# A change to a kernel

A Trainium2 kernel in Tile. Each change is traced through the code before it is run; then its result is given, and at the end why.

## The inputs

From the reference program:

~~~python
kernel_name = 'mk_adj_ffn_d2_adj_256_076f19'
~~~

The reference program's inputs, by name, type and shape:

~~~text
x: float32 [2708, 256]
adj: float32 [2708, 2708]
L0_gnn_weight: float32 [256, 256]
L0_gnn_conv_weight1: float32 [256, 1]
L0_gnn_conv_weight2: float32 [256, 1]
L0_gnn_bias: float32 [256]
L0_ffn_ln1_w: float32 [256]
L0_ffn_ln2_w: float32 [256]
L0_ffn_wq: float32 [256, 256]
L0_ffn_wk: float32 [128, 256]
L0_ffn_wv: float32 [128, 256]
L0_ffn_wo: float32 [256, 256]
L0_ffn_router_w: float32 [8, 256]
L0_ffn_w1: float32 [8, 682, 256]
L0_ffn_w2: float32 [8, 256, 682]
L0_ffn_w3: float32 [8, 682, 256]
L1_gnn_W: float32 [256, 256]
L1_gnn_b: float32 [256]
L1_gnn_S: float32 [512]
L1_ffn_router_w: float32 [8, 256]
L1_ffn_w1: float32 [8, 682, 256]
L1_ffn_w2: float32 [8, 256, 682]
L1_ffn_w3: float32 [8, 682, 256]
~~~

## The kernel

This version passes the check below. Parts that the changes do not touch are left out, as marked.

~~~python
from contextlib import ExitStack
import numpy as np
import concourse.bass as bass
import concourse.tile as tile
from concourse import mybir
from concourse._compat import with_exitstack
from concourse.masks import make_causal_mask, make_identity
F32 = mybir.dt.float32
# ... lines 9 to 14 stand in the diff
C = 256
KC = C // P
NT = (N + P - 1) // P
GW = 512
GROUPS = [(c, min(GW, N - c)) for c in range(0, N, GW)]
NH, NKV, HD = 4, 2, 64
NREP = NH // NKV
# ... lines 22 to 51 stand in the diff
    for i, w in enumerate((w_gnn0, w_gnn1)):
        wt = const.tile([P, KC, C], F32, name=f"wg{i}")
        nc.scalar.dma_start(out=wt, in_=w.rearrange("(k p) c -> p k c", p=P))
        wg.append(wt)
    brow = const.tile([P, 2, C], F32, name="brow")
    nc.scalar.dma_start(out=brow.rearrange("p a c -> p (a c)"), in_=bias_rows.to_broadcast([P, 2 * C]))
    rw = []
    for i, w in enumerate((r0, r1)):
        wt = const.tile([P, KC, NE], F32, name=f"rw{i}")
        nc.scalar.dma_start(out=wt, in_=w.rearrange("(k p) e -> p k e", p=P))
        rw.append(wt)
    ident = const.tile([P, P], F32, name="ident")
    make_identity(nc, ident)
    offdiag = const.tile([P, P], F32, name="offdiag")
    nc.vector.tensor_scalar(offdiag, ident, -1.0, 1.0, ALU.mult, ALU.add)
    mhalf = const.tile([P, 1], F32, name="mhalf")
    nc.gpsimd.memset(mhalf, -0.5)
# ... lines 69 to 74 stand in the diff
        rs = small.tile([P, 1], F32, tag="prs", name="prs")
        nc.gpsimd.tensor_tensor(out=rs[:r], in0=v[:r], in1=mhalf[:r], op=ALU.pow)
        return rs
    def layernorm(dst, src, r):
        st = small.tile([P, nc.vector.BN_STATS_DIM], F32, tag="st", name="st")
        nc.vector.bn_stats(out=st[:r], in_=src)
        mv = small.tile([P, nc.vector.BN_AGGR_DIM], F32, tag="mv", name="mv")
        nc.vector.bn_aggr(out=mv[:r], in_=st[:r])
        rs = power_mhalf(mv[:r, 1:2], r, 1.0, 1e-5)
        nc.vector.tensor_scalar(dst, src, mv[:r, 0:1], rs[:r], ALU.subtract, ALU.mult)
    def rmsnorm(dst, src, r):
        sq = rowp.tile([P, C], F32, tag="sq", name="sq")
        ss = small.tile([P, 1], F32, tag="ss", name="ss")
        nc.vector.scalar_tensor_tensor(sq[:r], src, 1.0, src, ALU.mult, ALU.mult, accum_out=ss[:r])
        rs = power_mhalf(ss[:r], r, 1.0 / C, 1e-6)
        nc.vector.tensor_scalar(dst, src, rs[:r], None, ALU.mult)
    def transpose_row(dst, src, r, psum, weight=None):
        pt = psum.tile([P, KC, P], F32, tag="tr", name="pt")
        for k in range(KC):
            nc.tensor.transpose(pt[:, k, :r], src[:r, k * P:(k + 1) * P], ident[:r, :r])
        if weight is None:
            nc.scalar.copy(dst, pt[:, :, :r])
        else:
# ... lines 98 to 104 stand in the diff
            keep = s.enter_context(tc.tile_pool(name=f"gkeep{layer}", bufs=1))
            adjp = s.enter_context(tc.tile_pool(name=f"adjp{layer}", bufs=3))
            h = keep.tile([P, NT, C], F32, name=f"h{layer}")
            dst_row = keep.tile([P, N], F32, name=f"dst_row{layer}")
            src_col = keep.tile([P, NT], F32, name=f"src_col{layer}")
            def load_adj(t):
                a = adjp.tile([P, N], F32, tag="adj", name=f"adj{layer}_{t}")
                nc.sync.dma_start(out=a[:rows(t)], in_=adj[t * P:t * P + rows(t), :])
                return a
            ahead = [load_adj(t) for t in range(2)]
            with tc.tile_pool(name=f"gprep{layer}", bufs=1) as prep, \
                    tc.tile_pool(name=f"gps{layer}", bufs=2, space=PSUM) as ps:
                xnT = prep.tile([P, KC, N], F32, name="xnT")
                hT = prep.tile([P, KC, N], F32, name="hT")
                vb = prep.tile([P, KC, P], F32, name="vb")
                for k in range(KC):
                    nc.vector.tensor_copy(vb[:, k, :], vec[:, v_dst + k:v_dst + k + 1].to_broadcast([P, P]))
                for t in range(NT):
                    r = rows(t)
                    xn = rowp.tile([P, C], F32, tag="xn", name="xn")
                    layernorm(xn[:r], X[:r, t, :], r)
                    transpose_row(xnT[:, :, t * P:t * P + r], xn, r, ps)
                psc = ps.tile([P, NT], F32, tag="psc", name="psc", bufs=1)
                for c0, wd in GROUPS:
                    for co in range(KC):
                        ph = ps.tile([P, GW], F32, tag="ph", name="ph")
                        for k in range(KC):
                            nc.tensor.matmul(ph[:, :wd], w[:, k, co * P:(co + 1) * P], xnT[:, k, c0:c0 + wd],
                                             start=(k == 0), stop=(k == KC - 1))
                        if layer == 0:
                            nc.scalar.copy(hT[:, co, c0:c0 + wd], ph[:, :wd])
                        else:
                            nc.scalar.activation(hT[:, co, c0:c0 + wd], ph[:, :wd], AF.Identity,
                                                 bias=vec[:, V_B1 + co:V_B1 + co + 1])
                    for t in range(c0 // P, (c0 + wd + P - 1) // P):
                        r = rows(t)
                        pn = ps.tile([P, C], F32, tag="pn", name="pn", bufs=1)
                        for k in range(KC):
                            nc.tensor.matmul(pn[:r], xnT[:, k, t * P:t * P + r], w[:, k, :],
                                             start=(k == 0), stop=(k == KC - 1))
                        if layer == 0:
                            nc.vector.tensor_copy(h[:r, t, :], pn[:r])
                        else:
                            nc.vector.tensor_tensor(h[:r, t, :], pn[:r], brow[:r, 1, :], ALU.add)
                        for k in range(KC):
                            nc.tensor.matmul(psc[:r, t:t + 1], hT[:, k, t * P:t * P + r],
                                             vec[:, v_src + k:v_src + k + 1],
                                             start=(k == 0), stop=(k == KC - 1))
                    pb = ps.tile([P, GW], F32, tag="pb", name="pb", bufs=1)
                    for k in range(KC):
                        nc.tensor.matmul(pb[:, :wd], vb[:, k, :], hT[:, k, c0:c0 + wd],
                                         start=(k == 0), stop=(k == KC - 1))
                    nc.vector.tensor_copy(dst_row[:, c0:c0 + wd], pb[:, :wd])
                nc.vector.tensor_copy(src_col[:, :NT - 1], psc[:, :NT - 1])
                r = rows(NT - 1)
                nc.vector.tensor_copy(src_col[:r, NT - 1:], psc[:r, NT - 1:])
            with tc.tile_pool(name=f"gwork{layer}", bufs=3) as work, \
                    tc.tile_pool(name=f"gpt{layer}", bufs=4) as ptp, \
                    tc.tile_pool(name=f"gps2{layer}", bufs=3, space=PSUM) as ps, \
                    tc.tile_pool(name=f"gpo{layer}", bufs=2, space=PSUM) as pso:
                def softmax_row(t, a):
                    r = rows(t)
                    u = work.tile([P, N], F32, tag="u", name=f"u{layer}_{t}")
                    nc.scalar.activation(u[:r], dst_row[:r], AF.Identity, bias=src_col[:r, t:t + 1])
                    slope = 0.2 if layer == 0 else 0.01
                    nc.vector.scalar_tensor_tensor(u[:r], u[:r], slope, u[:r], ALU.mult, ALU.max)
                    if layer == 1:
                        nc.vector.tensor_scalar(a[:r], a[:r], 0.0, NEG, ALU.is_equal, ALU.mult)
                        nc.vector.tensor_tensor(a[:r, t * P:t * P + r], a[:r, t * P:t * P + r],
                                                offdiag[:r, :r], ALU.mult)
                    nc.vector.tensor_tensor(u[:r], u[:r], a[:r], ALU.add)
                    nm = small.tile([P, 1], F32, tag="nm", name="nm")
                    nc.vector.tensor_reduce(nm[:r], u[:r], AX.X, ALU.max, negate=True)
                    sm = small.tile([P, 1], F32, tag="sm", name="sm")
                    nc.scalar.activation(u[:r], u[:r], AF.Exp, bias=nm[:r], accum_out=sm[:r])
                    ri = small.tile([P, 1], F32, tag="ri", name="ri")
                    nc.vector.reciprocal(ri[:r], sm[:r])
                    if layer == 1:
                        nc.vector.tensor_scalar(ri[:r], ri[:r], -1.0, None, ALU.mult)
                    return u, ri
                def aggregate(t, u):
                    r = rows(t)
                    po = pso.tile([P, C], F32, tag="po", name="po")
                    def product(j0, pT):
                        for j in range(j0, min(j0 + 4, NT)):
                            nc.tensor.matmul(po[:r], pT[:rows(j), j - j0, :r], h[:rows(j), j, :],
                                             start=(j == 0), stop=(j == NT - 1))
                    last = None
                    for b, j0 in enumerate(range(0, NT, 4)):
                        js = range(j0, min(j0 + 4, NT))
                        pt = ps.tile([P, 4, P], F32, tag="pt", name="pt")
                        pT = ptp.tile([P, 4, P], F32, tag="pT", name="pT")
                        for j in js:
                            nc.tensor.transpose(pt[:rows(j), j - j0, :r], u[:r, j * P:j * P + rows(j)],
                                                ident[:r, :r])
                        full = sum(rows(j) == P for j in js)
                        if b % 2:
                            nc.vector.tensor_copy(pT[:, :full, :r], pt[:, :full, :r])
                        else:
                            nc.scalar.copy(pT[:, :full, :r], pt[:, :full, :r])
                        if full < len(js):
                            q = rows(NT - 1)
                            nc.vector.tensor_copy(pT[:q, full, :r], pt[:q, full, :r])
                        if last is not None:
                            product(*last)
                        last = (j0, pT)
                    product(*last)
                    return po
                def finish(t, po, ri):
                    r = rows(t)
                    xt = X[:r, t, :]
                    if layer == 0:
                        nc.vector.scalar_tensor_tensor(xt, po[:r], ri[:r], xt, ALU.mult, ALU.add)
                        nc.gpsimd.tensor_tensor(out=xt, in0=xt, in1=brow[:r, 0, :], op=ALU.add)
                    else:
                        z = rowp.tile([P, C], F32, tag="z", name="z")
                        nc.vector.tensor_scalar(z[:r], po[:r], ri[:r], 88.0, ALU.mult, ALU.min)
                        nc.scalar.activation(z[:r], z[:r], AF.Exp)
                        nc.vector.tensor_scalar(z[:r], z[:r], 1.0, None, ALU.add)
                        nc.vector.reciprocal(z[:r], z[:r])
                        nc.gpsimd.tensor_tensor(out=xt, in0=xt, in1=z[:r], op=ALU.add)
                nxt = softmax_row(0, ahead[0])
                for t in range(NT):
                    cur = nxt
                    if t + 2 < NT:
                        ahead.append(load_adj(t + 2))
                    if t + 1 < NT:
# ... lines 232 to 238 stand in the diff
            kT = ap.tile([HA, NKV, N], F32, name="kT")
            V = ap.tile([P, NT, NKV, HA], F32, name="V")
            wo_sb = ap.tile([HA, NH, C], F32, name="wo_sb")
            nc.vector.memset(wo_sb[0:1], 0.0)
            nc.scalar.dma_start(out=wo_sb[1:HA], in_=wo.rearrange("(h d) c -> d h c", d=HD))
            ones = ap.tile([1, HA], F32, name="ones")
            nc.vector.memset(ones, 1.0)
            cmask = ap.tile([P, P], F32, name="cmask")
            make_causal_mask(nc, cmask, mask_val=NEG)
            cmaskT = ap.tile([P, P], F32, name="cmaskT")
            nc.gpsimd.memset(cmaskT, 0.0)
            nc.gpsimd.affine_select(out=cmaskT, in_=cmaskT, compare_op=ALU.is_ge, fill=NEG, base=0,
                                    pattern=[[1, P]], channel_multiplier=-1)
            nc.vector.memset(qT[:, NT - 1, :, :], 0.0)
            nc.vector.memset(V[:, :, :, 0:1], 1.0)
            with tc.tile_pool(name="af", bufs=2) as af, \
                    tc.tile_pool(name="afp", bufs=1, space=PSUM) as afp, \
                    tc.tile_pool(name="afs", bufs=3, space=PSUM) as afs:
                tb = af.tile([P, NT, 2 * HD], F32, name="tb", bufs=1)
                nc.scalar.dma_start(out=tb, in_=tab.rearrange("p (t d) -> p t d", t=NT))
                wq_sb = af.tile([P, KC, 2 * C], F32, name="wq_sb", bufs=1)
                nc.scalar.dma_start(out=wq_sb, in_=wqkv.rearrange("(k p) d -> p k d", p=P))
                def front(t):
                    r = rows(t)
                    layernorm(XB[:r, t, :], X[:r, t, :], r)
                    hn = rowp.tile([P, C], F32, tag="xn", name="hn")
                    rmsnorm(hn[:r], XB[:r, t, :], r)
                    hT = af.tile([P, KC, P], F32, tag="hT", name="hTt")
                    transpose_row(hT[:, :, :r], hn, r, afp, V_LN1)
                    pq = afp.tile([P, 2 * C], F32, tag="qkv", name="pq")
                    for k in range(KC):
                        nc.tensor.matmul(pq[:r], hT[:, k, :r], wq_sb[:, k, :],
                                         start=(k == 0), stop=(k == KC - 1))
                    nqk = NH + NKV
                    z = pq[:r, :nqk * HD].rearrange("p (h d) -> p h d", d=HD)
                    half = HD // 2
                    def over(a, b):
                        return tb[:r, t, a:b].unsqueeze(1).to_broadcast([r, nqk, b - a])
                    ra = af.tile([P, nqk, HD], F32, tag="ra", name="ra")
                    rb = af.tile([P, nqk, HD], F32, tag="rb", name="rb")
                    nc.vector.tensor_tensor(ra[:r], z, over(0, HD), ALU.mult)
                    nc.vector.tensor_tensor(rb[:r, :, :half], z[:, :, half:], over(HD, HD + half), ALU.mult)
                    nc.vector.tensor_tensor(rb[:r, :, half:], z[:, :, :half], over(HD + half, 2 * HD), ALU.mult)
                    nc.scalar.copy(V[:r, t, :, 1:], pq[:r, nqk * HD:].rearrange("p (h d) -> p h d", d=HD))
                    qk = af.tile([P, nqk, HA], F32, tag="qk", name="qk")
                    nc.gpsimd.memset(qk[:, :NH, 0:1], 0.0)
                    nc.gpsimd.memset(qk[:, NH:, 0:1], 1.0)
                    nc.gpsimd.tensor_tensor(out=qk[:r, :, 1:], in0=ra[:r], in1=rb[:r], op=ALU.add)
                    pqT = afp.tile([HA, NH, P], F32, tag="pqT", name="pqT")
                    for i in range(NH):
                        nc.tensor.transpose(pqT[:, i, :r], qk[:r, i, :], ident[:r, :r])
                    nc.scalar.copy(qT[:, t, :, :r], pqT[:, :, :r])
                    pkT = afp.tile([HA, NKV, P], F32, tag="pkT", name="pkT")
                    for i in range(NKV):
                        nc.tensor.transpose(pkT[:, i, :r], qk[:r, NH + i, :], ident[:r, :r])
                    nc.scalar.copy(kT[:, :, t * P:t * P + r], pkT[:, :, :r])
                def row_max(t):
                    r = rows(t)
                    end = t * P + r
                    chunks = [(c, min(GW, end - c)) for c in range(0, end, GW)]
                    mx = small.tile([P, NH, len(GROUPS)], F32, tag="mx", name="mx")
                    for i in range(NH):
                        for n, (c0, wd) in enumerate(chunks):
# ... lines 302 to 304 left out
                            if c0 + wd == end:
                                d = sc[:r, wd - r:wd]
                                nc.vector.tensor_tensor(d, d, cmask[:r, :r], ALU.add)
                            nc.vector.tensor_reduce(mx[:r, i, n:n + 1], sc[:r, :wd], AX.X, ALU.max)
                    nm = small.tile([P, NH], F32, tag="nmh", name="nmh")
                    nc.vector.tensor_reduce(nm[:r], mx[:r, :, :len(chunks)], AX.X, ALU.max, negate=True)
                    pm = afp.tile([1, NH, P], F32, tag="pm", name="pm")
                    for i in range(NH):
                        nc.tensor.transpose(pm[:, i, :r], nm[:r, i:i + 1], ident[:r, :r])
                    nc.vector.tensor_copy(qT[0:1, t, :, :r], pm[:, :, :r])
                for t in range(NT):
                    front(t)
                    if t:
                        row_max(t - 1)
                row_max(NT - 1)
            with tc.tile_pool(name="ab", bufs=2) as ab, \
                    tc.tile_pool(name="abe", bufs=4) as abe, \
                    tc.tile_pool(name="abs", bufs=3, space=PSUM) as abs_, \
                    tc.tile_pool(name="abo", bufs=2, space=PSUM) as abo, \
                    tc.tile_pool(name="abm", bufs=1, space=PSUM) as abm:
                W2 = NREP * P
                for t0 in range(0, NT, 2):
                    yT = ab.tile([HA, NKV, 2, NREP, P], F32, tag="yT", name="yT")
                    for g in range(NKV):
                        o = abo.tile([HA, 2 * W2], F32, tag="o", name="o")
                        nb = t0 + 2
                        def value(sb, e):
                            nc.tensor.matmul(o, V[:rows(sb), sb, g, :], e[:rows(sb)],
                                             start=(sb == 0), stop=(sb == nb - 1))
                        last = None
                        for sb in range(nb):
                            r = rows(sb)
                            c0 = W2 if sb == t0 + 1 else 0
                            heads = qT[:, t0 + (sb == t0 + 1):t0 + 2, g * NREP:(g + 1) * NREP, :]
                            st = abs_.tile([P, 2 * W2], F32, tag="st", name="stt")
                            nc.tensor.matmul(st[:r, c0:], kT[:, g, sb * P:sb * P + r], heads,
                                             start=True, stop=True)
                            if sb >= t0:
                                d = st[:r, c0:c0 + W2].rearrange("p (h c) -> p h c", h=NREP)
                                nc.vector.tensor_tensor(
                                    d, d, cmaskT[:r].unsqueeze(1).to_broadcast([r, NREP, P]), ALU.add)
                            e = abe.tile([P, 2 * W2], F32, tag="e", name="e")
                            if c0:
                                nc.gpsimd.memset(e[:r, :c0], 0.0)
                            nc.scalar.activation(e[:r, c0:], st[:r, c0:], AF.Exp, scale=1.0 / HD ** 0.5)
                            if last is not None:
                                value(*last)
                            last = (sb, e)
                        value(*last)
                        osb = ab.tile([HA, 2 * W2], F32, tag="osb", name="osb")
                        nc.scalar.copy(osb, o)
                        ri = ab.tile([1, 2 * W2], F32, tag="rio", name="rio")
                        nc.vector.reciprocal(ri, osb[0:1])
                        bc = abm.tile([HA, 2 * W2], F32, tag="bc", name="bc")
                        nc.tensor.matmul(bc, ones, ri, start=True, stop=True)
                        nc.vector.tensor_tensor(yT[:, g].rearrange("d j h c -> d (j h c)"), osb, bc, ALU.mult)
                    for j in range(2):
                        t = t0 + j
                        r = rows(t)
                        pw = abm.tile([P, C], F32, tag="pw", name="pw", bufs=2)
                        for i in range(NH):
                            nc.tensor.matmul(pw[:r], yT[:, i // NREP, j, i % NREP, :r], wo_sb[:, i, :],
# ... lines 367 to 396 stand in the diff
        nc.vector.reciprocal(sm, sm)
        tt(p, p, over(sm), ALU.mult)
        def best(q):
            top = narrow()
            red(top, q, AX.X, ALU.max)
            at = wide()
            tt(at, q, over(top), ALU.is_equal)
            tt(at, at, revb, ALU.mult)
            first = narrow()
            red(first, at, AX.X, ALU.max)
            hot = wide()
            tt(hot, revb, over(first), ALU.is_equal)
            return top, hot
        p1, hot1 = best(p)
        rest = wide()
        nc.vector.scalar_tensor_tensor(rest, hot1, -2.0, p, ALU.mult, ALU.add)
        p2, hot2 = best(rest)
        den = narrow()
# ... lines 415 to 502 stand in the diff
    c, s = np.cos(f), np.sin(f)
    tab = np.concatenate([c, c, -s, s], axis=1).astype(np.float32)
    return np.ascontiguousarray(tab.reshape(NT, P, 2 * HD).transpose(1, 0, 2).reshape(P, -1))
def kernel(**inputs):
    import concourse.bacc as bacc
    from concourse.bass_utils import run_bass_kernel_spmd
    a = {k: np.asarray(v) for k, v in inputs.items()}
    def col(v):
        return v.reshape(KC, P).T
    S = a["L1_gnn_S"]
    arrays = {
        "x": a["x"],
        "adj": a["adj"],
        "vecs": np.concatenate([
            col(a["L0_gnn_conv_weight1"]), col(a["L0_gnn_conv_weight2"]), col(S[:C]), col(S[C:]),
            col(a["L1_gnn_b"]), col(a["L0_ffn_ln1_w"]), col(a["L0_ffn_ln2_w"])], axis=1),
        "bias_rows": np.concatenate([a["L0_gnn_bias"], a["L1_gnn_b"]])[None, :],
        "tab": _rope_table(),
        "w_gnn0": a["L0_gnn_weight"],
        "w_gnn1": a["L1_gnn_W"].T,
        "wqkv": np.concatenate([a["L0_ffn_wq"], a["L0_ffn_wk"], a["L0_ffn_wv"]], axis=0).T,
# ... lines 524 to 527 left out
    for i in range(2):
        for n in ("w1", "w3"):
# ... lines 530 to 533 left out
    args = {k[3:]: nc.dram_tensor(k, v.shape, mybir.dt.from_np(v.dtype), kind="ExternalInput").ap()
            for k, v in arrays.items()}
    out = nc.dram_tensor("out", (N, C), F32, kind="ExternalOutput").ap()
# ... lines 537 to 540 left out
~~~

## The check

Each version is built for the chip and then run in the instruction-level simulator with its race detector on. The run must end, and the outputs must be finite and agree with the reference within bounds. A version can fail by a data race, a semaphore race, a deadlock, NaN or inf, wrong values, a read of memory that it has not written, or a refusal by the build. The simulator fills memory that was never written with NaN and refuses most reads of bytes that still belong to an earlier tile. Tile gives a tile its slot at its first write; tiles of one tag take their slots in the order in which the code first writes them, while other ready work may be reordered; a deadlock over slots is found when the kernel is built.

## Change 1, to the kernel above

~~~diff
--- before.py
+++ after.py
@@ -9,6 +9,8 @@
 AF = mybir.ActivationFunctionType
 ALU = mybir.AluOpType
 AX = mybir.AxisListType
+I32 = mybir.dt.int32
+PE, SP = mybir.EngineType.PE, mybir.EngineType.SP
 PSUM = bass.MemoryType.PSUM
 P = 128
 N = 2708
@@ -22,30 +24,27 @@
 HA = HD + 1
 NE = 8
 HID = 682
-HP = 114
-NHC = (HID + HP - 1) // HP
+NHC = (HID + P - 1) // P
+HH = HID // 2
+CAP = NT * P
+ROW = 268
+NS = (2 * N + NE * (P - 1)) // P
 NEG = -1e30
 V_C1, V_C2, V_SS, V_SD, V_B1, V_LN1, V_LN2 = range(0, 14, 2)
 def rows(t):
     return min(P, N - t * P)
 def hid_rows(k):
-    return min(HP, HID - k * HP)
+    return min(P, HID - k * P)
 @with_exitstack
 def adj_ffn_kernel(ctx, tc, x, adj, vecs, bias_rows, tab, w_gnn0, w_gnn1, wqkv, wo,
                    r0, r1, w1_0, w3_0, w2_0, w1_1, w3_1, w2_1, out):
     nc = tc.nc
     const = ctx.enter_context(tc.tile_pool(name="const", bufs=1))
     resid = ctx.enter_context(tc.tile_pool(name="resid", bufs=1))
-    wpool = ctx.enter_context(tc.tile_pool(name="wpool", bufs=2))
     small = ctx.enter_context(tc.tile_pool(name="small", bufs=4))
     rowp = ctx.enter_context(tc.tile_pool(name="rowp", bufs=3))
-    X = resid.tile([P, NT, C], F32, name="X")
-    for a in range(0, NT - 1, 7):
-        nc.sync.dma_start(
-            out=X[:, a:a + 7, :],
-            in_=x[a * P:(a + 7) * P, :].rearrange("(t p) c -> p t c", p=P),
-        )
-    nc.sync.dma_start(out=X[:rows(NT - 1), NT - 1, :], in_=x[(NT - 1) * P:, :])
+    XR = resid.tile([P, NT, ROW], F32, name="XR")
+    nc.gpsimd.memset(XR[:, :, C + 1 + NE:], 0.0)
     vec = const.tile([P, 14], F32, name="vec")
     nc.scalar.dma_start(out=vec, in_=vecs)
     wg = []
@@ -69,6 +68,24 @@
     rev = const.tile([P, NE], F32, name="rev")
     nc.gpsimd.iota(rev, pattern=[[-1, NE]], base=NE, channel_multiplier=0,
                    allow_small_or_imprecise_dtypes=True)
+    def ramp(name, shape, pattern, base=0, mult=0):
+        t = const.tile(shape, F32, name=name)
+        nc.gpsimd.iota(t, pattern=pattern, base=base, channel_multiplier=mult,
+                       allow_small_or_imprecise_dtypes=True)
+        return t
+    pidx = ramp("pidx", [P, 1], [[0, 1]], 0, 1)
+    part = ramp("part", [P, NE], [[CAP, NE]])
+    eidx = ramp("eidx", [P, NE], [[1, NE]])
+    steps = ramp("steps", [P, NT], [[P, NT]])
+    sidx = ramp("sidx", [P, NS], [[1, NS]])
+    upto = ramp("upto", [P, NE, NE], [[1, NE], [-1, NE]])
+    nc.vector.tensor_scalar(upto, upto, 0.0, None, ALU.is_ge)
+    tail = const.tile([P, 1], F32, name="tail")
+    nc.vector.tensor_scalar(tail, pidx, float(rows(NT - 1)), None, ALU.is_lt)
+    allones = const.tile([P, P], F32, name="allones")
+    nc.gpsimd.memset(allones, 1.0)
+    before = ramp("before", [P, P], [[1, P]], 0, -1)
+    nc.vector.tensor_scalar(before, before, 0.0, None, ALU.is_gt)
     def power_mhalf(src, r, mul, eps):
         v = small.tile([P, 1], F32, tag="pv", name="pv")
         nc.vector.tensor_scalar(v[:r], src, mul, eps, ALU.mult, ALU.add)
@@ -98,7 +115,17 @@
             for k in range(KC):
                 nc.scalar.activation(dst[:, k, :], pt[:, k, :r], AF.Copy,
                                      scale=vec[:, weight + k:weight + k + 1])
-    def gnn(layer):
+    def whole(a, b):
+        for t in range(0, NT - 1, 7):
+            yield a[:, t:t + 7, :], b[t * P:(t + 7) * P, :].rearrange("(t p) c -> p t c", p=P)
+        yield a[:rows(NT - 1), NT - 1, :], b[(NT - 1) * P:N, :]
+    def load_x(pool, src, layer):
+        X = pool.tile([P, NT, C], F32, name=f"X{layer}")
+        nc.gpsimd.memset(X[:, NT - 1, :], 0.0)
+        for a, b in whole(X, src):
+            nc.sync.dma_start(out=a, in_=b)
+        return X
+    def gnn(X, layer):
         v_src, v_dst = ((V_C1, V_C2), (V_SS, V_SD))[layer]
         w = wg[layer]
         with ExitStack() as s:
@@ -232,7 +259,7 @@
                         nxt = softmax_row(t + 1, ahead[t + 1])
                     po = aggregate(t, cur[0])
                     finish(t, po, cur[1])
-    def attention(XB):
+    def attention(X, XB):
         with ExitStack() as s:
             ap = s.enter_context(tc.tile_pool(name="attn", bufs=1))
             qT = ap.tile([HA, NT, NH, P], F32, name="qT")
@@ -367,30 +394,19 @@
                                              start=(i == 0), stop=(i == NH - 1))
                         nc.vector.tensor_tensor(XB[:r, t, :], pw[:r], XB[:r, t, :], ALU.add)
                         nc.gpsimd.tensor_tensor(out=X[:r, t, :], in0=X[:r, t, :], in1=XB[:r, t, :], op=ALU.add)
-    def load_expert(w1, w3, w2, e):
-        a = wpool.tile([P, KC, HID], F32, tag="w1", name="w1s")
-        nc.sync.dma_start(out=a, in_=w1[:, e, :].rearrange("(k p) h -> p k h", p=P))
-        b = wpool.tile([P, KC, HID], F32, tag="w3", name="w3s")
-        nc.sync.dma_start(out=b, in_=w3[:, e, :].rearrange("(k p) h -> p k h", p=P))
-        c = wpool.tile([HP, NHC, C], F32, tag="w2", name="w2s")
-        cut = (NHC - 1) * HP
-        nc.sync.dma_start(out=c[:, :NHC - 1, :], in_=w2[e, :cut, :].rearrange("(k p) c -> p k c", p=HP))
-        nc.sync.dma_start(out=c[:HID - cut, NHC - 1, :], in_=w2[e, cut:, :])
-        return a, b, c
-    def gates(pool, G, lg, r, t0, nt):
+    def gates(pool, lg):
         def wide():
-            return pool.tile([P, nt, NE], F32, tag=f"wide{nt}", name="gw", bufs=8)[:r]
+            return pool.tile([P, NT, NE], F32, tag="wide", name="gw", bufs=10)
         def narrow():
-            return pool.tile([P, nt], F32, tag=f"narrow{nt}", name="gn", bufs=8)[:r]
+            return pool.tile([P, NT], F32, tag="narrow", name="gn", bufs=8)
         def over(a):
-            return a.unsqueeze(2).to_broadcast([r, nt, NE])
+            return a.unsqueeze(2).to_broadcast([P, NT, NE])
         tt, red = nc.vector.tensor_tensor, nc.vector.tensor_reduce
-        revb = rev[:r].unsqueeze(1).to_broadcast([r, nt, NE])
-        l = lg[:r, t0:t0 + nt, :]
+        revb = rev.unsqueeze(1).to_broadcast([P, NT, NE])
         m = narrow()
-        red(m, l, AX.X, ALU.max)
+        red(m, lg, AX.X, ALU.max)
         p = wide()
-        tt(p, l, over(m), ALU.subtract)
+        tt(p, lg, over(m), ALU.subtract)
         nc.scalar.activation(p, p, AF.Exp)
         sm = narrow()
         red(sm, p, AX.X, ALU.add)
@@ -415,88 +431,223 @@
         tt(den, p1, p2, ALU.add)
         nc.vector.tensor_scalar(den, den, 1e-9, None, ALU.add)
         nc.vector.reciprocal(den, den)
-        tt(hot1, hot1, hot2, ALU.add)
-        tt(hot1, hot1, p, ALU.mult)
-        tt(G[:r, t0:t0 + nt, :], hot1, over(den), ALU.mult)
-    def experts(layer, XB, weights, first):
+        g = wide()
+        tt(g, hot1, hot2, ALU.add)
+        tt(g, g, p, ALU.mult)
+        tt(g, g, over(den), ALU.mult)
+        for hot in (hot1, hot2):
+            nc.vector.tensor_scalar(hot[:, NT - 1, :], hot[:, NT - 1, :], tail, None, ALU.mult)
+        return g, hot1, hot2
+    def places(pool, ps, xr, hot1, hot2):
+        tt, red = nc.vector.tensor_tensor, nc.vector.tensor_reduce
+        hot = pool.tile([P, NT, NE], F32, name="hot")
+        tt(hot, hot1, hot2, ALU.add)
+        flat = hot.rearrange("p t e -> p (t e)")
+        pr = ps.tile([P, NT, NE], F32, tag="pr", name="pr", bufs=1)
+        nc.tensor.matmul(pr.rearrange("p t e -> p (t e)"), before, flat, start=True, stop=True)
+        pc = ps.tile([P, NT, NE], F32, tag="pc", name="pc", bufs=1)
+        nc.tensor.matmul(pc.rearrange("p t e -> p (t e)"), allones, flat, start=True, stop=True)
+        run = pool.tile([P, NT, NE], F32, tag="run", name="run", bufs=2)
+        nc.vector.tensor_copy(run, pc)
+        step = 1
+        while step < NT:
+            nxt = pool.tile([P, NT, NE], F32, tag="run", name="run", bufs=2)
+            nc.vector.tensor_copy(nxt[:, :step], run[:, :step])
+            tt(nxt[:, step:], run[:, step:], run[:, :NT - step], ALU.add)
+            run = nxt
+            step *= 2
+        rank = pool.tile([P, NT, NE], F32, name="rank")
+        tt(rank, pr, part.unsqueeze(1).to_broadcast([P, NT, NE]), ALU.add)
+        tt(rank[:, 1:], rank[:, 1:], run[:, :NT - 1], ALU.add)
+        pos = []
+        for i, h in enumerate((hot1, hot2)):
+            tt(h, h, rank, ALU.mult)
+            pf = pool.tile([P, NT], F32, name=f"pf{i}")
+            red(pf, h, AX.X, ALU.add)
+            pi = pool.tile([P, NT], I32, name=f"pi{i}")
+            nc.vector.tensor_copy(pi, pf)
+            pos.append(pi)
+        return pos, run[:, NT - 1, :]
+    def slots(keep, pool, cnt):
+        tt, red = nc.vector.tensor_tensor, nc.vector.tensor_reduce
+        def tile3(a, b, name):
+            return pool.tile([P, a, b], F32, tag=name, name=name)
+        full = tile3(NE, NT, "full")
+        tt(full, cnt.unsqueeze(2).to_broadcast([P, NE, NT]),
+           steps.unsqueeze(1).to_broadcast([P, NE, NT]), ALU.is_gt)
+        nb = pool.tile([P, NE], F32, name="nb")
+        red(nb, full, AX.X, ALU.add)
+        lower = tile3(NE, NE, "lower")
+        tt(lower, nb.unsqueeze(1).to_broadcast([P, NE, NE]), upto, ALU.mult)
+        incl = pool.tile([P, NE], F32, name="incl")
+        red(incl, lower, AX.X, ALU.add)
+        past = tile3(NS, NE, "past")
+        tt(past, incl.unsqueeze(1).to_broadcast([P, NS, NE]),
+           sidx.unsqueeze(2).to_broadcast([P, NS, NE]), ALU.is_le)
+        ex = pool.tile([P, NS], F32, name="ex")
+        red(ex, past, AX.X, ALU.add)
+        tt(past, past, nb.unsqueeze(1).to_broadcast([P, NS, NE]), ALU.mult)
+        j = pool.tile([P, NS], F32, name="jrow")
+        red(j, past, AX.X, ALU.add)
+        tt(j, sidx, j, ALU.subtract)
+        nc.vector.tensor_scalar(j, j, float(P), None, ALU.mult)
+        own = keep.tile([P, NS, NE], F32, name="own")
+        tt(own, ex.unsqueeze(2).to_broadcast([P, NS, NE]),
+           eidx.unsqueeze(1).to_broadcast([P, NS, NE]), ALU.is_equal)
+        used = tile3(NS, NE, "used")
+        tt(used, own, cnt.unsqueeze(1).to_broadcast([P, NS, NE]), ALU.mult)
+        left = pool.tile([P, NS], F32, name="left")
+        red(left, used, AX.X, ALU.add)
+        tt(left, left, j, ALU.subtract)
+        live = keep.tile([P, NS], I32, name="live")
+        nc.vector.tensor_scalar(live, left, pidx, None, ALU.is_gt)
+        nc.vector.tensor_scalar(ex, ex, float(NE - 1), None, ALU.min)
+        row = pool.tile([P, NS], F32, name="rowf")
+        nc.vector.scalar_tensor_tensor(row, ex, float(CAP), j, ALU.mult, ALU.add)
+        nc.vector.tensor_scalar(row, row, float(NE * CAP - P), None, ALU.min)
+        tab = keep.tile([P, 2, NS], I32, name="stab")
+        nc.vector.tensor_copy(tab[:, 0, :], ex)
+        nc.vector.tensor_copy(tab[:, 1, :], row)
+        return tab, own, live
+    def experts(layer, XB, w1, w3, w2, xs, acc):
         with ExitStack() as s:
-            fp = s.enter_context(tc.tile_pool(name=f"ffn{layer}", bufs=1))
-            flatT = fp.tile([P, KC, N], F32, name=f"flatT{layer}")
-            G = fp.tile([P, NT, NE], F32, name=f"G{layer}")
-            lg = fp.tile([P, NT, NE], F32, name=f"lg{layer}")
-            hp = s.enter_context(tc.tile_pool(name=f"hh{layer}", bufs=2))
-            sp = s.enter_context(tc.tile_pool(name=f"sil{layer}", bufs=3))
-            with tc.tile_pool(name=f"fps{layer}", bufs=3, space=PSUM) as ps:
+            keep = s.enter_context(tc.tile_pool(name=f"ekeep{layer}", bufs=1))
+            w1s = keep.tile([P, NE, KC, HID], F32, name="w1s")
+            w3s = keep.tile([P, NE, KC, HID], F32, name="w3s")
+            w2s = keep.tile([P, NE, NHC, C], F32, name="w2s")
+            cut = (NHC - 1) * P
+            for e in range(NE):
+                nc.sync.dma_start(out=w1s[:, e], in_=w1[:, e, :].rearrange("(k p) h -> p k h", p=P))
+                nc.sync.dma_start(out=w3s[:, e], in_=w3[:, e, :].rearrange("(k p) h -> p k h", p=P))
+                nc.sync.dma_start(out=w2s[:, e, :NHC - 1, :],
+                                  in_=w2[e, :cut, :].rearrange("(k p) c -> p k c", p=P))
+                nc.sync.dma_start(out=w2s[:HID - cut, e, NHC - 1, :], in_=w2[e, cut:, :])
+            tab, own, live = None, None, None
+            idx = keep.tile([P, NS], I32, name="idx")
+            nc.gpsimd.iota(idx, pattern=[[0, NS]], base=N, channel_multiplier=1)
+            with tc.tile_pool(name=f"route{layer}", bufs=1) as rp, \
+                    tc.tile_pool(name=f"fps{layer}", bufs=2, space=PSUM) as ps:
+                xr = XR
+                nc.gpsimd.iota(xr[:, :, C:C + 1].bitcast(I32), pattern=[[P, NT], [0, 1]], base=0,
+                               channel_multiplier=1)
                 pg = ps.tile([P, NT, NE], F32, tag="pg", name="pg", bufs=1)
                 for t in range(NT):
+                    if layer == 0:
+                        rmsnorm(xr[:, t, :C], XB[:, t, :], P)
+                    xT = rowp.tile([P, KC, P], F32, tag="xT", name="xT")
+                    transpose_row(xT, xr[:, t, :], P, ps, V_LN2 if layer == 0 else None)
+                    for k in range(KC):
+                        nc.tensor.matmul(pg[:, t, :], xT[:, k, :], rw[layer][:, k, :],
+                                         start=(k == 0), stop=(k == KC - 1))
+                lg = rp.tile([P, NT, NE], F32, name="lg")
+                nc.vector.tensor_copy(lg, pg)
+                g, hot1, hot2 = gates(rp, lg)
+                nc.vector.tensor_copy(xr[:, :, C + 1:C + 1 + NE], g)
+                pos, cnt = places(rp, ps, xr, hot1, hot2)
+                for t in range(NT):
                     r = rows(t)
-                    xn = rowp.tile([P, C], F32, tag="xn", name="xn")
-                    if layer == 0:
-                        rmsnorm(xn[:r], XB[:r, t, :], r)
-                    else:
-                        layernorm(xn[:r], X[:r, t, :], r)
-                    transpose_row(flatT[:, :, t * P:t * P + r], xn, r, ps, V_LN2 if layer == 0 else None)
-                    for k in range(KC):
-                        nc.tensor.matmul(pg[:r, t, :], flatT[:, k, t * P:t * P + r], rw[layer][:, k, :],
-                                         start=(k == 0), stop=(k == KC - 1))
-                r = rows(NT - 1)
-                nc.vector.tensor_copy(lg[:, :NT - 1, :], pg[:, :NT - 1, :])
-                nc.vector.tensor_copy(lg[:r, NT - 1, :], pg[:r, NT - 1, :])
-            with tc.tile_pool(name=f"gate{layer}", bufs=1) as gp:
-                gates(gp, G, lg, P, 0, NT - 1)
-                gates(gp, G, lg, rows(NT - 1), NT - 1, 1)
-            with tc.tile_pool(name=f"fpu{layer}", bufs=2, space=PSUM) as pu, \
-                    tc.tile_pool(name=f"fpy{layer}", bufs=3, space=PSUM) as py:
-                def up(e, w, c0, wd):
-                    hh = hp.tile([HP, NHC, GW], F32, tag="hh", name="hh")
-                    for k in range(NHC):
-                        q = hid_rows(k)
-                        pp = []
-                        for wi in w[:2]:
-                            p = pu.tile([P, GW], F32, tag=f"p{len(pp)}", name="pup")
-                            for c in range(KC):
-                                nc.tensor.matmul(p[:q, :wd], wi[:, c, k * HP:k * HP + q],
-                                                 flatT[:, c, c0:c0 + wd],
-                                                 start=(c == 0), stop=(c == KC - 1))
-                            pp.append(p)
-                        sl = sp.tile([HP, GW], F32, tag="sl", name="sl")
-                        nc.scalar.activation(sl[:q, :wd], pp[0][:q, :wd], AF.Silu)
-                        nc.vector.tensor_tensor(hh[:q, k, :wd], sl[:q, :wd], pp[1][:q, :wd], ALU.mult)
-                    return hh
-                def down(e, w, c0, wd, hh):
-                    for t in range(c0 // P, (c0 + wd + P - 1) // P):
-                        r = rows(t)
-                        y = py.tile([P, C], F32, tag="y", name="y")
-                        a = t * P - c0
-                        for k in range(NHC):
-                            q = hid_rows(k)
-                            nc.tensor.matmul(y[:r], hh[:q, k, a:a + r], w[2][:q, k, :],
-                                             start=(k == 0), stop=(k == NHC - 1))
-                        xt = X[:r, t, :]
-                        nc.vector.scalar_tensor_tensor(xt, y[:r], G[:r, t, e:e + 1], xt, ALU.mult, ALU.add)
-                        if layer == 1 and e == NE - 1:
-                            nc.sync.dma_start(out=out[t * P:t * P + r, :], in_=xt)
-                last, nxt = None, first
-                for e in range(NE):
-                    w = nxt
-                    for n, (c0, wd) in enumerate(GROUPS):
-                        hh = up(e, w, c0, wd)
-                        if last is not None:
-                            down(*last)
-                        last = (e, w, c0, wd, hh)
-                        if n == 1 and e + 1 < NE:
-                            nxt = load_expert(*weights, e + 1)
-                down(*last)
-    wts0, wts1 = (w1_0, w3_0, w2_0), (w1_1, w3_1, w2_1)
-    gnn(0)
-    with tc.tile_pool(name="xb", bufs=1) as xbp:
-        XB = xbp.tile([P, NT, C], F32, name="XB")
-        first = load_expert(*wts0, 0)
-        attention(XB)
-        experts(0, XB, wts0, first)
-    gnn(1)
-    first = load_expert(*wts1, 0)
-    experts(1, None, wts1, first)
+                    for p in pos:
+                        nc.gpsimd.indirect_dma_start(
+                            out=xs[:, :], out_offset=bass.IndirectOffsetOnAxis(ap=p[:r, t:t + 1], axis=0),
+                            in_=xr[:r, t, :], in_offset=None)
+                tab, own, live = slots(keep, rp, cnt)
+            with tc.tile_pool(name=f"slot{layer}", bufs=2) as sp, \
+                    tc.tile_pool(name=f"fpu{layer}", bufs=2, space=PSUM) as pu, \
+                    tc.tile_pool(name=f"fpt{layer}", bufs=1, space=PSUM) as pt_:
+                def fetch(k):
+                    row = nc.values_load(tab[0:1, 1, k:k + 1], engines=[SP], min_val=0,
+                                         max_val=NE * CAP - P,
+                                         skip_runtime_bounds_check_because="the table is clamped")
+                    xt = sp.tile([P, ROW], F32, tag="xt", name="xt", bufs=3)
+                    nc.sync.dma_start(out=xt, in_=xs[bass.ds(row, P), :])
+                    return xt
+                def front(k, xt):
+                    gk = sp.tile([P, 1], F32, tag="gk", name="gk", bufs=4)
+                    gj = sp.tile([P, NE], F32, tag="gj", name="gj")
+                    nc.vector.scalar_tensor_tensor(gj, own[:, k, :], 1.0, xt[:, C + 1:C + 1 + NE],
+                                                   ALU.mult, ALU.mult, accum_out=gk)
+                    nc.vector.copy_predicated(idx[:, k:k + 1], live[:, k:k + 1], xt[:, C:C + 1].bitcast(I32))
+                    xT = sp.tile([P, KC, P], F32, tag="xT", name="xTs")
+                    transpose_row(xT, xt, P, pt_, V_LN2 if layer == 0 else None)
+                    return xT, gk
+                def up(h, w, xT, hid):
+                    a, b = h * HH, (h + 1) * HH
+                    pp = []
+                    for i, wi in enumerate((w1s, w3s)):
+                        p = pu.tile([P, HH], F32, tag=f"p{i}", name="pup")
+                        for c in range(KC):
+                            nc.tensor.matmul(p, xT[:, c, :], wi[:, bass.ds(w, 1), c, a:b],
+                                             start=(c == 0), stop=(c == KC - 1))
+                        pp.append(p)
+                    sl = sp.tile([P, HH], F32, tag="sl", name="sl")
+                    nc.scalar.activation(sl, pp[0], AF.Silu)
+                    nc.vector.tensor_tensor(hid[:, a:b], sl, pp[1], ALU.mult)
+                def turn(hid):
+                    hT = sp.tile([P, NHC, P], F32, tag="hT", name="hT")
+                    for g in range(2):
+                        pt = pt_.tile([P, 3, P], F32, tag="ph", name="ph", bufs=2)
+                        for i in range(3):
+                            n = 3 * g + i
+                            nc.tensor.transpose(pt[:hid_rows(n), i, :], hid[:, n * P:n * P + hid_rows(n)], ident)
+                        copy = nc.scalar.copy if g else nc.vector.tensor_copy
+                        if g:
+                            nc.scalar.copy(hT[:, 3:5, :], pt[:, 0:2, :])
+                            nc.scalar.copy(hT[:HID - cut, 5, :], pt[:HID - cut, 2, :])
+                        else:
+                            nc.vector.tensor_copy(hT[:, 0:3, :], pt)
+                    return hT
+                def down(k, w, hT, gk):
+                    y = pt_.tile([P, C], F32, tag="y", name="y")
+                    for n in range(NHC):
+                        q = hid_rows(n)
+                        nc.tensor.matmul(y, hT[:q, n, :], w2s[:q, bass.ds(w, 1), n, :],
+                                         start=(n == 0), stop=(n == NHC - 1))
+                    ys = sp.tile([P, C], F32, tag="ys", name="ys", bufs=3)
+                    nc.vector.tensor_scalar(ys, y, gk, None, ALU.mult)
+                    nc.gpsimd.indirect_dma_start(
+                        out=acc[:, :], out_offset=bass.IndirectOffsetOnAxis(ap=idx[:, k:k + 1], axis=0),
+                        in_=ys, in_offset=None, compute_op=ALU.add)
+                xt = [fetch(k) for k in range(2)]
+                nxt = front(0, xt[0])
+                last = None
+                for k in range(NS):
+                    if k + 2 < NS:
+                        xt.append(fetch(k + 2))
+                    w = nc.values_load(tab[0:1, 0, k:k + 1], engines=[PE], min_val=0, max_val=NE - 1,
+                                       skip_runtime_bounds_check_because="the table is clamped")
+                    xT, gk = nxt
+                    hid = sp.tile([P, HID], F32, tag="hid", name="hid")
+                    up(0, w, xT, hid)
+                    hT = turn(last[2]) if last is not None else None
+                    up(1, w, xT, hid)
+                    if k + 1 < NS:
+                        nxt = front(k + 1, xt[k + 1])
+                    if last is not None:
+                        down(last[0], last[1], hT, last[3])
+                    last = (k, w, hid, gk)
+                hT = turn(last[2])
+                down(last[0], last[1], hT, last[3])
+    dram = ctx.enter_context(tc.tile_pool(name="dram", bufs=1, space=bass.MemoryType.DRAM))
+    xs = [dram.tile([NE * CAP, ROW], F32, name=f"xs{i}") for i in range(2)]
+    acc = [dram.tile([N + P, C], F32, name=f"acc{i}") for i in range(2)]
+    with tc.tile_pool(name="x0", bufs=1) as xp:
+        X = load_x(xp, x, 0)
+        gnn(X, 0)
+        nc.gpsimd.memset(XR[:, NT - 1, :], 0.0)
+        attention(X, XR[:, :, :C])
+        for a, b in whole(X, acc[0]):
+            nc.sync.dma_start(out=b, in_=a)
+    experts(0, XR[:, :, :C], w1_0, w3_0, w2_0, xs[0], acc[0])
+    with tc.tile_pool(name="x1", bufs=1) as xp:
+        X = load_x(xp, acc[0], 1)
+        gnn(X, 1)
+        for a, b in whole(X, acc[1]):
+            nc.sync.dma_start(out=b, in_=a)
+        for t in range(NT):
+            layernorm(XR[:, t, :C], X[:, t, :], P)
+    experts(1, None, w1_1, w3_1, w2_1, xs[1], acc[1])
+    nc.sync.dma_start(out=out.rearrange("n c -> (n c)").rearrange("(p f) -> p f", p=P),
+                      in_=acc[1][:N, :].rearrange("n c -> (n c)").rearrange("(p f) -> p f", p=P))
 def _rope_table():
     inv = 1.0 / 10000.0 ** (np.arange(0, HD, 2, dtype=np.float32) / HD)
     f = np.outer(np.arange(NT * P, dtype=np.float32), inv).astype(np.float32)
~~~

### Trace

1. The diff, in order.
 - Constants: `NHC` = 6 (chunks of 128, last 42), `HH` = 341, `CAP` = 22*128 = 2816, `ROW` = 268, `NS` = (5416+1016)//128 = 50.
 - `wpool` and resident `X` go; `XR` [128,22,268] arrives, with columns 265..267 memset.
 - New const ramps and masks (`pidx`, `part`, `upto`, `before`, `allones`, `tail`).
 - `whole`, `load_x`; `gnn` and `attention` take `X`.
 - `gates` becomes one full pass returning `g, hot1, hot2`; `places` and `slots` are new.
 - `experts` is rewritten: resident weights, indirect scatter into `xs`, dynamic `fetch`, `front`, `up`, `turn`, `down`, accumulating scatter into `acc`.
 - The driver: DRAM tiles `xs[0..1]` [22528,268], `acc[0..1]` [2836,256], two scoped `X` tiles, final DRAM copy to `out`.

2. Space in the slot phase, in bytes per partition. The keep pool holds `w1s` 43648, `w3s` 43648, `w2s` 49152, `own` 1600, `live` 224, `idx` 224, `tab` 400, giving 138896. `XR` is 23584. Const totals about 9152, small 1536, rowp four tags of three 1024-byte slots, 12288. The slot pool is `xt` 3264, `xT` 2048, `sl` 2752, `hid` 5504, `hT` 6144, `ys` 3072, `gk` and `gj` 192, giving 22976. The sum is 208432 against about 208 KiB. It fits by about 4,400 bytes.

3. PSUM. Route: `tr` 2, `pg`, `pr`, `pc` make 5 banks. Slot: `p0` 2, `p1` 2, `tr` 1, `ph` 2, `y` 1 make 8. A `pup` tile is 341*4 = 1364 bytes and `ph` is 1536, each inside 2 KiB. GpSimd takes no PSUM operand in the new code; PSUM is evacuated by vector and scalar instructions.

4. Does the padded last tile carry unwritten rows? Row tile 21 holds 20 tokens. `load_x` memsets `X[:, NT - 1, :]` before the DMA, and the driver memsets `XR[:, NT - 1, :]` before attention. Router row norms then read zeros in rows 20..127, and eps keeps the power finite. In layer 1 `layernorm` reads `X`, whose tail is zero. Columns 256 and 257..264 are written by the iota and `tensor_copy(... g)` before the scatter. The `xr` source is fully written.

5. Slots of tags in `gates`. `wide` is requested for p, at, hot1, rest, at, hot2, g: seven of ten. `narrow` is requested for m, sm, top, first, top, first, den: seven of eight. The tag `run` has 2 buffers and alternates; each step reads only the previous one. No slot cycle appears.

6. Ranks. `before[p, i]` = i > p, so `pr` counts earlier tokens of the tile, and `run` is the inclusive prefix of tile counts with steps 1,2,4,8,16. `rank` adds `run[:, :NT - 1]` and 2816*e. Positions are unique and below 22528. `hot` is summed before `h` is multiplied, and only r rows are scattered, so the tail is excluded.

7. Slot table. Blocks of expert e number ceil(cnt/128); `ex` counts experts whose inclusive total is <= k. `j` = 128*(k - previous blocks). For k past the used blocks `ex` is 8 before the clamp, `own` is all 0, `left` = -j, which is at most 0 since `j` = 128*(k - total) >= 0. Then `live` is 0. `row` is clamped to 22400, so `fetch` stays inside 22528 rows.

8. Duplicate destinations in one accumulating scatter? `idx` starts as N+p, and live rows replace it with the token id. Within an expert block tokens are distinct, and N+p are distinct and at most 2835 < 2836. Unique indices hold, which is what the Trainium skill asks in "DMA: Bandwidth & Descriptors". Different scatters name `acc[:, :]`, a pool tile whose overlapping accesses are tracked and ordered.

9. Who writes the bytes that `fetch` reads? The only writers of `xs` are `out=xs[:, :], out_offset=...ap=p[:r, t:t + 1]`. They write exactly 2*2708 = 5416 distinct rows of 22528. No memset or DMA initialises the rest. `fetch` reads 128 whole rows, `xs[bass.ds(row, P), :]`. Fully used blocks could cover 5416 rows only if all counts were multiples of 128; 5416 = 42*128 + 40, so at least one used block has a short tail. Also 50 blocks of 128 = 6400 rows are requested in all.

10. First trip: k = 0 reads expert 0 rows 0..127, finite if cnt0 >= 128. A middle trip at the end of an expert's rows has, say, 40 live rows and 88 unwritten. Last trip, k = 49: at most 42+8 = 50 blocks are used, and if k = 49 is unused it reads rows from the clamped region near 22400, which need 2816 tokens of expert 7 to be fully written. Unwritten DRAM rows are filled with NaN by the simulator.

11. Does a line contain that NaN? `copy_predicated` guards only `idx`. `front` multiplies `own[:, k, :]` by `xt[:, C + 1:...]`: 0*NaN is NaN, so `gk` is NaN on dead rows. `transpose_row(xT, xt, P, ...)` has all 128 rows as its input, and `hid` and `ys` follow for those rows. No mask, maximum or select touches them. The scatter sends them to rows N+p of `acc`, which themselves were never written, since `whole` stops at N. `acc[1][:N]` feeds `out`, so row isolation might keep the final rows clean if the transpose moves data exactly. The Trainium skill in "TensorE: Matmul & The Clock Gate" gives the transpose as `in.T @ identity`, under which NaN times 0 would also spread to live tokens. In either reading NaN occurs on the way.

12. Remaining places. `up` passes `wi[:, bass.ds(w, 1), c, a:b]` as [128,1,341] against a 2-D output; element counts agree, and the builder's view of the extra unit axis is not printed. `down` uses the previous trip's `w`, carried in `last`. `turn` copies chunks 3,4 whole and 42 rows of chunk 5, and `down` reads `hT[:q]` with q = 42, so nothing unwritten is read there. The final copy splits 2708*256/128 = 5416 elements per row evenly.

13. Forecast. Space, tags, ranks and unique indices close. The uninitialised `xs` rows, and the trash rows of `acc`, are met on every schedule because 5416 is not a multiple of 128. NaN travels through `xt`, `gk`, `hid` and `ys` with no guard. The failure expected first is NaN on the way; the doubt is whether NaN confined to discarded rows is tolerated.

Verdict before the run: it produces NaN or inf (chance of passing: 34 in 100).

### Result

The version produced NaN or inf.

~~~text
NonfiniteError: xs0_114 has 9380 nan elements, 27.34375%
~~~

## Trying a fix

Step 9 found it: `xs0_114` is layer 0's `xs`; 9380 = 35 * 268, and 35/128 = 27.34375%, so one `fetch` met 35 unwritten rows. The repair tried here initialises both `xs` tiles before the scatters, and the trash rows of both `acc` tiles, which step 11 noted.

~~~diff
--- before.py
+++ after.py
@@ -45,5 +45,5 @@
     rowp = ctx.enter_context(tc.tile_pool(name="rowp", bufs=3))
     XR = resid.tile([P, NT, ROW], F32, name="XR")
-    nc.gpsimd.memset(XR[:, :, C + 1 + NE:], 0.0)
+    nc.gpsimd.memset(XR, 0.0)
     vec = const.tile([P, 14], F32, name="vec")
     nc.scalar.dma_start(out=vec, in_=vecs)
@@ -631,4 +631,8 @@
     xs = [dram.tile([NE * CAP, ROW], F32, name=f"xs{i}") for i in range(2)]
     acc = [dram.tile([N + P, C], F32, name=f"acc{i}") for i in range(2)]
+    for i in range(2):
+        for e in range(NE):
+            nc.sync.dma_start(out=xs[i][e * CAP:(e + 1) * CAP, :].rearrange("(p t) c -> p t c", p=P), in_=XR)
+        nc.sync.dma_start(out=acc[i][N:N + P, :], in_=XR[:, 0, :C])
     with tc.tile_pool(name="x0", bufs=1) as xp:
         X = load_x(xp, x, 0)
~~~

Eight copies of the zeroed `XR`, 2816 rows each, cover all 22528 rows of each `xs`, and `acc` rows N to N+127 start at zero. Rows of `xs` that no scatter writes then carry zero features and gates. No SBUF is added, and later writes to `XR` and the scatters must wait for the 18 DMAs. The risk is a second fault in the slot phase, such as ordering of the indirect scatters or dynamic reads, that the NaN hid. Chance of passing: 75 in 100.

The patched version passed the check.

The run confirms that zeroing both `xs` tiles before the scatters removes the NaN; the patched version was not run on a chip. It cures the fault by giving every row a value, at the price of 18 extra DMAs that early writes to `XR` must wait for. The fill of the `acc` trash rows was not tested alone, so the run does not show that the check needs it.

## Why change 1 failed

The deciding rule is the check's: memory that was never written is NaN, and a DRAM tile is no exception. Before the change no `xs` existed: the experts read `flatT[:, c, c0:c0 + wd]`, whose every column had been written from a real token.

On a chip the unwritten rows of `xs` would hold leftover bytes. Their sums target rows N+p, outside `acc[1][:N, :]`, but their values cross the transpose, which the Trainium skill gives as `in.T @ identity` in "TensorE: Matmul & The Clock Gate". Whether leftover NaN bits would harm live tokens is unclear.

The trace in hindsight. Step 9 decided it, by setting the writers of `xs` against the 128-row reads. Step 10's split of 40 live and 88 unwritten rows was only an example. Its last trip is wrong: at least 43 blocks are used, so for an unused k = 49 `j` is at most 128 * 6 = 768 and `row` at most 19712 + 768 = 20480. Such a slot reads rows of expert 7's region, written or not, the clamp at 22400 does not act, and 2816 tokens of expert 7 are not needed. Step 2 leaves `tab` unpadded (400 bytes, where 32-byte padding gives 416), so the margin is 16 bytes smaller; it still fits. Neither slip touches the forecast.

Step 13 also named the trash rows of `acc`. The patched version initialises them together with `xs`, so whether this check accepts accumulation onto unwritten rows is not shown. The doubt about NaN confined to discarded rows is settled, because the check objects to `xs0` data itself. The spread through the transpose in step 11 stays open, while the unit axis in step 12 was accepted by the build, since the failing version reached the simulator.

To carry over. When a dense pass is replaced by scattering rows into a DRAM buffer and reading fixed 128-row blocks back, count the rows written against the rows each block reads, including partial last blocks and clamped unused ones.
